# A change to a kernel

A Trainium2 kernel in raw Bass. Each change is traced through the code before it is run; then its result is given, and at the end why.

## The inputs

From the reference program:

~~~python
kernel_name = 'mk_seq_postln_d1_jaxref_r8_d91f28'
~~~

The reference program's inputs, by name, type and shape:

~~~text
L0_attn_x: float32 [8, 512, 256]
L0_attn_w_qkv: float32 [256, 768]
L0_attn_w_out: float32 [256, 256]
L0_ffn_gate_w: float32 [16, 256]
L0_ffn_gate_b: float32 [16]
L0_ffn_w1: float32 [16, 176, 256]
L0_ffn_b1: float32 [16, 176]
L0_ffn_w2: float32 [16, 256, 176]
L0_ffn_b2: float32 [16, 256]
L0_ffn_w3: float32 [16, 176, 256]
L0_ffn_b3: float32 [16, 176]
L0_ffn_ws1: float32 [352, 256]
L0_ffn_bs1: float32 [352]
L0_ffn_ws2: float32 [256, 352]
L0_ffn_bs2: float32 [256]
L0_ffn_ws3: float32 [352, 256]
L0_ffn_bs3: float32 [352]
~~~

## The kernel

This version passes the check below. Parts that the changes do not touch are left out, as marked.

~~~python
from contextlib import ExitStack
import numpy as np
import concourse.bass as bass
from concourse import mybir
P = 128
B, S, D = 8, 512, 256
HEADS, HD = 16, 16
E, H, HS, TOP_K = 16, 176, 352, 6
KD = D // P
QT = S // P
GH = 4
NG = HEADS // GH
SUBS = 8
STACK = 6 * HD
SHIFT_ROWS = 3
# ... lines 16 to 18 left out
T_ALL = B * S
# ... lines 20 to 35 left out
ST = 3
HALF = 2
HT_TOK = HALF * P
HALVES = T_ALL // HT_TOK
HC1 = 10
DEEP = 3
PART_ROOM = 13
T1 = ST * HC1
T_SH = ST * HALVES
# ... lines 45 to 127 left out
W_ORDER = (0, 1, 14, 2, 3, 4, 5, 6, 7, 8, 9, 10, 11, 12, 13, 15)
W_ITEM_AT = {2: 6, 3: 7, 6: 8, 9: 9, 12: 10, 14: 11, 17: 12, 18: 13, 20: 14}
W_LOAD_AT = {13: 12, 15: 13, 17: 14}
W_FRONT, W_ON_SP = max(W_ITEM_AT.values()) + 1, min(W_LOAD_AT.values())
LATE_W = W_ITEMS - W_FRONT
LATE_TURNS, END_TURNS, PE_TURNS = 4, 1, 2
LATE_FROM = (0, 19, 28, 37)
LATE_W_AT = {LATE_FROM[m] + 4 + half: (m, half) for m in range(LATE_W) for half in range(2)}
LATE_LOAD_AT = {LATE_FROM[m] + half: (m, half) for m in range(LATE_W) for half in range(2)}
LATE_CHECK = 4
ON_PE = UNROLL * PE_TURNS
BIAS_LOADS = 16
BIAS_LOAD_AT = {n + 3: n for n in range(BIAS_LOADS)}
END_LOADS = BLOCKS - LAST_BLOCKS - END_TURNS * UNROLL
END_LOAD_AT = {END_LOADS + n: n for n in range(ST + 1)}
END_SPLIT_AT = {END_LOADS + 7 + 2 * i: i for i in range(ST)}
assert END_LOADS >= 4 * (T_ALL // P)
assert (W_ORDER[W_FRONT - ST] - (E - TOP_K)) * T_ALL >= P * (ON_PE + LATE_CHECK)
assert all((e - (E - TOP_K)) * T_ALL >= P * (UNROLL * LATE_TURNS + LATE_CHECK) for e in W_ORDER[W_FRONT - ST + 1:])
# ... lines 147 to 153 stand in the diff
CLEARED, CONSTS = 11, 14
Y_PIECES = B - 1
Y_ROWS = P * -(-(T_ALL + P) // (P * Y_PIECES))
GAP, GAP2 = 352, 3672
def fills_of(g, s):
    done = sum(FILLS_OF_SUB[g][:s])
    return tuple(range(done, done + FILLS_OF_SUB[g][s]))
def key_of(stage, g=None):
    return [k for k in MISC if MISC[k] == stage and g in (None, k[0])][0]
def has(b, g, stage):
    first, last = isinstance(b, int) and b == 0, isinstance(b, int) and b == B - 1
    if first and stage in BATCH_BEFORE:
        return False
    return not (last and (stage in NEXT_BATCH or (stage == "m" and g == NG - 1)))
MISC_FIRST = [k for k in MISC if has(0, k[0], MISC[k])]
def fill_of(n, b=1):
    return n % 2, (b - 1) * (len(MISC) // 2) + (n + 1) // 2
def fill_no(b, key):
# ... lines 172 to 183 left out
def postln_layer(nc, xT, x, wqk, wv, wo, gw, gb, ws, we, be, b13, b2s, out):
# ... lines 185 to 192 left out
    def sb(name, shape, dt=fp32, where=ctx):
        return where.enter_context(nc.sbuf_tensor(name, shape, dt))
    def sa(name, shape, dt=fp32):
        return sb(name, shape, dt, phase_a)
    with ctx:
        x1_d = nc.dram_tensor("x1_d", (T_ALL + P, D), fp32).ap()
        z_d = nc.dram_tensor("z_d", (T_ALL + P, D), fp32).ap()
        y_d = nc.dram_tensor("y_d", (T_ALL + P, D), fp32).ap()
# ... lines 201 to 260 left out
        before = sa("before", [P, P], bf16)
# ... lines 262 to 295 left out
        hidden = [sb(f"hidden{n}", [P, HT_TOK]) for n in range(2)]
        h_hi = [sb(f"h_hi{n}", [P, HT_TOK], f32r) for n in range(2)]
        h_lo = [sb(f"h_lo{n}", [P, HT_TOK], f32r) for n in range(2)]
        X1T = [sb("x1T_0", [P, 2, KD, HT_TOK], f32r), sb("x1T_1", [P, 2, KD, HT_TOK], f32r, phase_s)]
# ... lines 300 to 304 left out
        x1T_raw = [sb(f"x1T_raw{n}", [P, KD, HT_TOK], where=phase_z) for n in range(2)]
        phase_z.close()
        y_sb = [sb(f"y_sb{n}", [P, D]) for n in range(4)]
        xb = [sb(f"xb{n}", [P, PAY]) for n in range(4)]
        sb("front_room", [P, PART_ROOM * W_E + W_COLS], where=phase_d)
        hidden.append(sb("hidden2", [P, HT_TOK], where=phase_d))
        h_hi.append(sb("h_hi2", [P, HT_TOK], f32r, phase_d))
        h_lo.append(sb("h_lo2", [P, HT_TOK], f32r, phase_d))
        phase_d.close()
        w_all = sb("we_hi_lo", [P, E, 2, W_COLS], f32r, phase_b)
        w_flat = w_all[:].rearrange("p e n c -> p (e n c)")
        phase_b.close()
        end_raw = sb("end_raw", [P, ST, 6 * P])
        w_end = sb("w_end", [P, ST, 2, 6, P], f32r)
        W_END = [w_end[:, :, n] for n in range(2)]
        X1T_END = [X1T[0], sb("x1T_end", [P, 2, KD, HT_TOK], f32r)]
        x1T_late = [sb(f"x1T_late{n}", [P, KD, HT_TOK]) for n in range(HALVES - HC1 - 1)]
        fin_x = [sb(f"fin_x{n}", [P, HALF, D]) for n in range(HALVES)]
        fin_z = [sb(f"fin_z{n}", [P, HALF, D]) for n in range(HALVES)]
        fin_y = [sb(f"fin_y{n}", [P, HALF, D]) for n in range(HALVES)]
        fin_stats = sb("fin_stats", [P, HALVES, HALF, 6])
        fin_mv = sb("fin_mv", [P, HALVES, HALF, 2])
# ... lines 327 to 332 stand in the diff
        ov = psum[:, 6, :]
        shared = [psum[:, n, :] for n in (3, 7)]
        shared_late = [psum[:, n, :] for n in (6, 7)]
        PROLOGUE_BANKS = [psum[:, n, :] for n in (2, 0, 1, 3, 6, 7)]
        uv_ps = [psum[:, n, :] for n in range(DEEP)]
        y_ps = [psum[:, 4 + n, :] for n in range(2)]
        late_ps = [psum[:, n, :] for n in (5, 4, 2, 3, 6, 7)]
        xt_ps = [psum[:, n, :] for n in (2, 6)]
        ht_ps = [psum[:, n, :] for n in (3, 7)]
        tables_ps = psum[:, 3, :]
        wqk_loaded = sem("wqk_loaded")
        w_loaded = sem("w_loaded")
        gw_loaded = sem("gw_loaded")
        xT_loaded = sem("xT_loaded")
        xres_loaded = sem("xres_loaded")
        cleared = sem("cleared")
        ones_set = sem("ones_set")
        consts = sem("consts")
        warm_set = sem("warm_set")
# ... lines 352 to 409 left out
        h_lo_done = sem("h_lo_done")
        down_done = sem("down_done")
# ... lines 412 to 437 left out
        fin_loaded = [sem(f"fin_loaded{n}") for n in range(HALVES)]
        fin_third_loaded = [sem(f"fin_third_loaded{n}") for n in range(HALVES)]
        fin_sum = sem("fin_sum")
# ... lines 441 to 457 left out
        def x1T_of(hc):
            return x1T_d[hc // 2, :, :, hc % 2 * HT_TOK:hc % 2 * HT_TOK + HT_TOK]
        def raw_x1T(hc):
            if hc < HC1 + 1:
                return x1T_raw[hc % 2], x1T_loaded[hc % 2], 16 * (hc // 2 + 1)
            return x1T_late[hc - HC1 - 1], late_loaded[hc - HC1 - 1], 16
        def x1T_at(hc):
            return (X1T if hc < HC1 + 1 else X1T_END)[hc % 2]
        def weights_at(T):
            return W if T < T1 else W_END
        def rows_of(flat, hc):
            rows = flat[hc * HT_TOK:hc * HT_TOK + HT_TOK]
            return rows.rearrange("(p q) d -> p q d", q=HALF)
        def in_order(src, dst, hc):
            return (src[:].rearrange("p k (t q) -> p k q t", q=HALF), dst.rearrange("p k (q t) -> p k q t", q=HALF))
        def split_x1_of(T):
            return T // ST + 1 if T % ST == 1 and T // ST + 1 < HALVES else None
        def tokens_of(rows, t):
            return rows[t * S:t * S + S].rearrange("(q p) d -> p q d", p=P)
# ... lines 477 to 479 left out
            return j0 + (k // UNROLL) * UNROLL, k % UNROLL
        def by_blocks(eng, body):
            for turn in range(LATE_TURNS):
                body(UNROLL * turn, turn == 0, False)
            with eng.Fori(0, BLOCKS // UNROLL - LATE_TURNS - END_TURNS) as turn:
                body(UNROLL * turn + LATE_TURNS * UNROLL, False, False)
            for turn in range(BLOCKS // UNROLL - END_TURNS, BLOCKS // UNROLL):
                body(UNROLL * turn, False, False)
            body(BLOCKS - LAST_BLOCKS, False, True)
        def adds_by_turns(eng, body):
            a_turn = 16 * (UNROLL // SUMS)
            for turn in range(LATE_TURNS):
                body(UNROLL * turn, a_turn * turn, turn == 0, False)
            with eng.Fori(0, BLOCKS // UNROLL - LATE_TURNS - END_TURNS) as turn:
                body(UNROLL * turn + LATE_TURNS * UNROLL, a_turn * turn + a_turn * LATE_TURNS, False, False)
            for turn in range(BLOCKS // UNROLL - END_TURNS, BLOCKS // UNROLL):
                body(UNROLL * turn, a_turn * turn, False, False)
            body(BLOCKS - LAST_BLOCKS, a_turn * (BLOCKS // UNROLL), False, True)
# ... lines 498 to 504 stand in the diff
            return y_ps[hc % 2] if hc < HC1 else late_ps[hc - HC1]
        def unit_rows(i, q):
            return fin_x[i][:, q, :] if i < HC1 else sum_of(i)[:, q * D:q * D + D]
        def units_before(m, late):
            return sum((i >= HC1) == late for i in FINAL_ORDER[:m])
        @block.sync
        def _(sp):
            sp.dma_start(wqk_raw, wqk).then_inc(wqk_loaded, 16)
            sp.dma_start(xT_raw[:], xT[0]).then_inc(xT_loaded, 16)
            sp.dma_start(wv_raw, wv).then_inc(w_loaded, 16)
            sp.dma_start(wo_raw, wo).then_inc(w_loaded, 16)
            sp.dma_start(gw_raw[:], gw).then_inc(gw_loaded, 16)
            sp.dma_start(gate_b[:], gb).then_inc(gw_loaded, 16)
            def load_stack(nb, par, half):
                stacks = ((stack_q[par], Q_BLOCKS), (stack_k[par], K_BLOCKS))
                for n, part in ((0, 0), (1, 0), (0, 1), (0, 2), (1, 1), (1, 2)):
                    tile = 2 * half + n
                    if nb == 0 and tile == K_BY_ACT and part == 0:
# ... lines 523 to 539 left out
            def set_third_sum(piece):
                rows = y_d[Y_ROWS * piece:min(Y_ROWS * piece + Y_ROWS, T_ALL + P)]
                sp.dma_start(rows.rearrange("(q p) d -> p q d", p=P),
                             pad_block[:, 0:D].unsqueeze(1).to_broadcast([P, rows.shape[0] // P, D])).then_inc(y_set, 16)
# ... lines 544 to 608 left out
            def store_pads():
# ... lines 610 to 612 left out
                for e in range(0, E, 4):
                    rows = nc.values_load_multi_w_load_instructions(
                        pad_rows[0:1, e:e + 4], engines=[mybir.EngineType.SP], min_val=0, max_val=UNUSED_ROW,
                        skip_runtime_bounds_check_because="an expert's rows end inside its region")[1]
                    for n, r in enumerate(rows):
# ... lines 618 to 624 left out
            def load_blocks(j0, first, last):
                rows = []
                for q in range(0, UNROLL, 4):
                    rows += nc.values_load_multi_w_load_instructions(
                        table[0:1, bass.ds(j0 + q, 4)], engines=[mybir.EngineType.SP], min_val=0,
                        max_val=UNUSED_ROW, skip_runtime_bounds_check_because="clamped to the unused row")[1]
                if first:
# ... lines 632 to 634 left out
                    sp.wait_ge(x1T_lo_done, HC1 + 1)
                for k in range(blocks_of(last)):
# ... lines 637 to 639 left out
                    sp.dma_start(xb[k % 4][:], xs_d[bass.ds(rows[k], P), :]).then_inc(xb_loaded[k % 4], 16)
            def load_final(i, src, dst):
                sp.dma_start(dst[i][:], rows_of(src, i)).then_inc((fin_third_loaded if src is y_d else fin_loaded)[i], 16)
            def store_final(k):
                i = FINAL_ORDER[k]
                sp.wait_ge(fin_done, k + 1)
                sp.dma_start(rows_of(out, i), fin_x[i][:]).then_inc(out_stored, 16)
# ... lines 647 to 656 left out
            late = T_ALL + P - HC1 * HT_TOK
            sp.dma_start(z_d[HC1 * HT_TOK:T_ALL + P].rearrange("(q p) d -> p q d", p=P),
# ... lines 659 to 672 left out
            for hc in range(HC1 + 2, HALVES):
                load_x1T(hc)
            for n, src, dst in ((0, x1_d, fin_x), (1, z_d, fin_z), (2, y_d, fin_y)):
                sp.wait_ge(added[n], 16 * ((BLOCKS + SUMS - 1 - n) // SUMS))
                for i in FINAL_ORDER[:FINAL_FIRST]:
                    load_final(i, src, dst)
            for i in FINAL_ORDER[FINAL_FIRST:]:
                load_final(i, x1_d, fin_x)
                load_final(i, z_d, fin_z)
                load_final(i, y_d, fin_y)
            for k in range(HALVES):
                store_final(k)
            sp.wait_ge(out_stored, 16 * HALVES)
        @block.tensor
        def _(pe):
# ... lines 688 to 698 left out
            def scores_for_max(G, par, g, f):
# ... lines 700 to 705 left out
                for i, h in enumerate(heads):
                    head = GH * g + h
                    nc.tensor.matmul(sm[bank][:, i * width:(i + 1) * width],
                                     stack_q[par][0:STACK, head, qt * P:qt * P + P],
                                     stack_k[par][0:STACK, head, 0:width], start=i == 0, stop=False,
                                     skip_group_check=True)
                n_heads = len(heads)
                diagonal = sm[bank][:, 0:n_heads * width].rearrange("p (h k) -> p h k", h=n_heads)[:, :, width - P:width]
                nc.tensor.matmul(diagonal, ident_bf[:], causal[:].unsqueeze(1).to_broadcast([P, n_heads, P]),
                                 start=False, stop=True, skip_group_check=True).then_inc(sm_full, 1)
            def scores(G, par, g, s):
                for f in PROB_FILLS_OF_SUB[s]:
# ... lines 718 to 722 left out
                    for i, h in enumerate(heads):
# ... lines 724 to 729 left out
            def attend(G, par, g, kt):
# ... lines 731 to 733 left out
                for j in range(GH):
                    last = nc.tensor.matmul(ov[32 * j:32 * j + 32, kt * P:S], values[par][:, kt, GH * g + j, :],
                                            probs[kt][:, j, :], start=kt == 0, stop=kt == QT - 1,
                                            skip_group_check=True)
# ... lines 738 to 780 left out
            def rank(misc, full, t):
                pe.wait_ge(router_step, STEPS_R * (t + 1))
                nc.tensor.matmul(misc[:, 0:QT * E], before[:], chosen[:].rearrange("p q e -> p (q e)"), start=True,
                                 stop=False, skip_group_check=True)
                for qt in range(QT):
                    if qt < QT - 1:
                        nc.tensor.matmul(misc[:, (qt + 1) * E:QT * E], ones_bf[:],
                                         chosen[:, qt, :].unsqueeze(1).to_broadcast([P, QT - 1 - qt, E]),
                                         start=False, stop=False, skip_group_check=True)
                    last = nc.tensor.matmul(misc[:, QT * E:QT * E + E], ones_bf[:], chosen[:, qt, :], start=False,
                                            stop=qt == QT - 1, skip_group_check=True)
                last.then_inc(full, 1)
            def misc_stage(b, g, stage, bank, tp=0):
# ... lines 794 to 796 left out
                elif stage[0] == "v":
                    project_v(misc, full, int(stage[1]))
                elif stage == "m":
                    transpose_max(misc, full, 4 * b + (g + 1), (g + 1) % 2)
                elif stage[0] == "t":
# ... lines 802 to 804 left out
                elif stage[0] == "p":
                    project_out(misc, full, b - 1, int(stage[1]))
                elif stage[0] == "x":
# ... lines 808 to 810 left out
                elif stage == "r":
# ... lines 812 to 818 left out
            def iteration(b, par):
                whole = isinstance(b, int)
                for g in range(NG):
# ... lines 822 to 826 left out
                    for s in range(SUBS):
                        stage = MISC.get((g, s))
                        for step in PE_ORDER[g][s]:
# ... lines 830 to 834 left out
                            elif step in "FG":
# ... lines 836 to 848 left out
                            elif step == "M" and stage in NEXT_BATCH:
# ... lines 850 to 852 left out
            for n, stage in enumerate(PROLOGUE[:-1]):
# ... lines 854 to 858 left out
            warm_up(KEEP_WARM, sm[-1])
            pe.wait_ge(stack_loaded[0], 192)
            for G in range(2):
                for f in range(FILLS):
                    scores_for_max(G, 0, G, f)
                    if (G, f) == (1, 1):
                        for bank in range(2):
                            pe.wait_ge(misc_free[bank], 3)
                        transpose_max(*fill(fill_of(len(PROLOGUE))), 0, 0)
            pe.wait_ge(ones_set, 2)
            pe.wait_ge(w_lo_done, 4)
            for b in range(B):
                iteration(b, b % 2)
            def epilogue(t):
                if t == 0:
                    for kt in (1, 2, 3):
                        attend(NG * B - 1, LAST % 2, NG - 1, kt)
                if t == ROWS_TILE:
                    transpose_out(NG * B - 1)
# ... lines 878 to 884 stand in the diff
                    pe.wait_ge(end_lo, t + 1)
                if t == 0:
                    pe.wait_ge(x1T_lo_done, hc + 1)
                if T in (T1, T1 + 1):
                    pe.wait_ge(hb_done, BLOCKS - 1 + T - T1)
                elif T >= T1:
                    pe.wait_ge(hidden_done, T - 1)
                elif T >= DEEP:
                    pe.wait_ge(hidden_done, T - DEEP + 1)
                src = x1T_at(hc)
                for i in range(2):
                    last = three_pass(uv_ps[n][:, i * HT_TOK:(i + 1) * HT_TOK],
                                      lambda a, k: weights_at(T)[a][:, t, 2 * i + k, :],
                                      lambda b, k: src[:, b, k, :])
                last.then_inc(uv_tile_full, 1)
            def shared_down(T):
                t, hc, n = T % ST, T // ST, deep_of(T)
                pe.wait_ge(h_lo_done, T + 1)
                if t == 0 and hc in (HC1, HC1 + 1):
                    pe.wait_ge(y_out, BLOCKS - 1 + hc - HC1)
                elif t == 0 and 2 <= hc < HC1:
                    pe.wait_ge(z_done, hc - 1)
                for j in range(HALF):
                    for m, (a, b) in enumerate(PARTS3):
# ... lines 909 to 924 stand in the diff
                nc.tensor.transpose(tables_ps[0:4, 0:P], of_block[:], ident[:])
                for q in range(2):
                    last = nc.tensor.matmul(tables_ps[:, P + q * P:2 * P + q * P],
                                            expert_of[:, q:q + 1].to_broadcast([P, P]), ident[:], start=True, stop=True)
                last.then_inc(blocks_full, 1)
            def x_rows(j0, k):
                pe.wait_ge(xb_loaded[k % 4], 4 * j0 + 16 * (k // 4 + 1))
                for d in range(KD):
                    last = nc.tensor.transpose(xt_ps[k % 2][:, d * P:d * P + P], xb[k % 4][:, d * P:d * P + P], ident[:])
                last.then_inc(xt_full, 1)
            def block_up(j0, k, e, at, first):
                uv = uv_ps[k % 2][:, 0:UP]
                if not (first and k < 2):
                    pe.wait_ge(hb_done, j0 + (k - 1))
                pe.wait_ge(x_lo_done, j0 + (k + 1))
                on_pe = isinstance(j0, int) and j0 < ON_PE
                if not on_pe:
                    pe.wait_ge(seeded, j0 + (k + 1 - ON_PE))
# ... lines 943 to 945 left out
                for d in range(KD):
                    for a, b in PARTS3:
                        last = nc.tensor.matmul(uv, (xb_hi, xb_lo)[a][k % 2][:, d, :],
                                                w_flat[:, bass.ds(at + b * W_COLS + d * UP, UP)],
                                                start=False, stop=d == KD - 1 and (a, b) == PARTS3[-1],
                                                skip_group_check=not on_pe)
                last.then_inc(uv_full, 1)
            def block_hT(j0, k, early):
# ... lines 954 to 956 left out
                elif k == 0:
# ... lines 958 to 961 left out
            def block_down(j0, k, at, early):
# ... lines 963 to 965 left out
                elif k == 0:
                    pe.wait_ge(z_done, HC1)
# ... lines 968 to 1016 left out
            for T in range(T1):
                shared_up(T)
                if T >= DEEP:
                    shared_down(T - DEEP)
                epilogue(T)
                if T == TABLE_TILES[2]:
                    block_tables()
            for T in range(T1 - DEEP, T1):
                shared_down(T)
            expert_nos = tables[:, 2:4, :].rearrange("o q j -> o (q j)")
            pe.wait_ge(bias_step, 8)
            next_four = [nc.alloc_registers(f"next_four{n}", engines=[mybir.EngineType.PE]) for n in range(4)]
            two_before = [nc.alloc_registers(f"two_before{n}", engines=[mybir.EngineType.PE]) for n in range(2)]
            pe.wait_ge(tables_loaded, 64)
            pe.wait_ge(wt_lo, W_FRONT)
            for k in range(2):
                x_rows(0, k)
            by_blocks(pe, blocks)
            earlier = [nc.snap(r, min_val=0, max_val=W_E * (E - 1)) for r in two_before]
            end, k = BLOCKS - LAST_BLOCKS, LAST_BLOCKS - 1
            shared_up(T1)
            block_hT(end, k, False)
            block_down(end, k - 1, earlier[0], False)
            shared_up(T1 + 1)
# ... lines 1041 to 1055 stand in the diff
                return nc.scalar.activation(dst, src, ACT.Copy, scale=scale)
            def probabilities(G, fills):
                for f in fills:
                    kt, heads = PROB_FILLS[f]
                    n, width = len(heads), S - kt * P
                    act.wait_ge(st_full, SF * G + (f + 1))
                    if not (isinstance(G, int) and G == 0):
                        act.wait_ge(pv_done, 4 * G + (kt - 3))
                    nc.scalar.activation(probs[kt][:, heads[0]:heads[0] + n, :],
                                         st[f % ST_BANKS][:, 0:n * width].rearrange("p (h t) -> p h t", h=n),
                                         ACT.Exp).then_inc(exp_done, 1)
            def split_w(i):
                e = W_ORDER[i - ST] if i >= ST else None
                if e == AFTER_SCORES:
                    act.wait_ge(st_full, SF * NG * B)
                if e == AFTER_ATTEND:
                    act.wait_ge(pv_done, 4 * NG * B)
                if e == AFTER_ROUTER:
                    act.wait_ge(router_step, STEPS_R * B)
# ... lines 1075 to 1086 left out
            def misc_stage(b, g, stage, no, misc=None):
# ... lines 1088 to 1092 left out
                if misc is None:
# ... lines 1094 to 1104 left out
                elif stage[0] == "v":
# ... lines 1106 to 1108 left out
                elif stage == "m":
# ... lines 1110 to 1116 left out
                elif stage[0] == "t":
# ... lines 1118 to 1121 left out
                elif stage[0] == "x":
# ... lines 1123 to 1136 left out
            def split_x1(hc):
                src, loaded, value = raw_x1T(hc)
                act.wait_ge(loaded, value)
                if hc >= 2 and hc != HC1 + 1:
# ... lines 1141 to 1173 left out
            for n, stage in enumerate(PROLOGUE[:-1]):
                misc_stage(-1, 0, stage, fill_of(n + 1), PROLOGUE_BANKS[n])
                if n == K_BY_ACT:
                    bank, count = fill_of(n + 1)
                    act.wait_ge(misc_free[bank], count)
                    for j in range(len(K_BLOCKS)):
                        if K_BLOCKS[j] == 0:
                            act.dma_start(stack_k[0][j:STACK:STACK // HD, 0:HEADS // 2, :],
                                          parts[1][0][:, 0, :]).then_inc(stack_loaded[0], 16)
            split_x(1)
            misc_stage(-1, 3, "m", fill_of(len(PROLOGUE)))
            act.wait_ge(w_lo_done, 4)
            for b in range(B):
                iteration(b, b % 2)
            def epilogue(t):
                if t == ROWS_TILE - 1:
                    read_attn(NG * B - 1)
                for stage in EPILOGUE_AT.get(t, ()):
                    no = epilogue_fill(stage)
                    misc_stage(B, 0, stage, no, shared_late[no[0]])
# ... lines 1194 to 1210 stand in the diff
                act.wait_ge(xt_full, j0 + (k + 1))
                if not (early and k < 2):
                    act.wait_ge(uv_full, j0 + (k - 1))
                copy(xb_hi[k % 2][:], xt_ps[k % 2][:, 0:D].rearrange("p (d t) -> p d t", d=KD)).then_inc(x_hi_done, 1)
            def high_h(j0, k, early):
                act.wait_ge(ht_full, j0 + (k + 1))
                if not (early and k < 2):
                    act.wait_ge(y_full, j0 + (k - 1))
                copy(hb_hi[k % 2][:], ht_ps[k % 2][:, 0:D].rearrange("p (d t) -> p d t", d=KD)).then_inc(hb_hi_done, 1)
            def block_silu(j0, k, early):
                act.wait_ge(uv_full, j0 + (k + 1))
                if not (early and k < 2):
                    act.wait_ge(ht_full, j0 + (k - 1))
                nc.scalar.activation(hb[k % 2][:, 0:H], uv_ps[k % 2][:, 0:H], ACT.Silu).then_inc(silu_done, 1)
            def seed_biases(j0, k, e):
                act.wait_ge(hb_done, j0 + (k + 1))
                copy(uv_ps[k % 2][:, 0:UP], bias_tab[:, bass.ds(e * UP, UP)]).then_inc(seeded, 1)
            def split_end_w(i):
                act.wait_ge(end_loaded, 16 * ST)
                copy(W_END[0][:, i], end_raw[:, i].rearrange("p (s n) -> p s n", s=6)).then_inc(end_hi, 1)
            def weigh(j0, k, adds, early):
# ... lines 1232 to 1235 left out
                elif k == 0:
                    for n in range(2):
                        act.wait_ge(z_stored[n], 16 * (HC1 // 2))
# ... lines 1239 to 1242 left out
            def load_late_w(m, half):
                if m == 0:
                    act.wait_ge(down_done, T1)
# ... lines 1246 to 1249 left out
            def load_biases(n):
                rows = be.rearrange("(n e) u -> n (e u)", n=BIAS_LOADS)
                size = E // BIAS_LOADS * UP
                act.dma_start(bias_tab[:, n * size:n * size + size],
                              rows[n:n + 1, :].to_broadcast([P, size])).then_inc(tab_loaded, 16)
            def load_end(n):
                if n < ST:
                    act.dma_start(end_raw[:, n], ws[n]).then_inc(end_loaded, 16)
                else:
                    act.dma_start(x1T_late[0][:], x1T_of(HC1 + 1)).then_inc(late_loaded[0], 16)
# ... lines 1260 to 1276 left out
            def blocks(j0, adds, first, last):
# ... lines 1278 to 1280 left out
                for k in range(blocks_of(last)):
                    if k in seeds and k not in experts:
# ... lines 1283 to 1286 left out
                        experts.update({group + n: r for n, r in enumerate(loaded)})
# ... lines 1288 to 1308 left out
            def normalized(m):
                i = FINAL_ORDER[m]
                act.wait_ge(fin_shift_done, [first <= m for first, _ in FINAL_GROUPS].count(True))
                for q in range(HALF):
                    last = nc.scalar.activation(fin_x[i][:, q, :], unit_rows(i, q), ACT.Identity,
# ... lines 1314 to 1331 left out
            for T in range(T1):
# ... lines 1333 to 1337 left out
                if T % ST == ST - 1 and T // ST + 3 < HC1 + 1:
# ... lines 1339 to 1341 left out
                if split_x1_of(T) is not None:
# ... lines 1343 to 1352 left out
            high(T1 - 1)
            store_z(HC1 - 2)
            store_z(HC1 - 1)
# ... lines 1356 to 1364 left out
            silu(T1)
            high_h(end, k, False)
            weigh(end, k - 1, adds, False)
            silu(T1 + 1)
            high(T1)
            split_x1(HC1 + 1)
            weigh(end, k, adds, False)
            for T in range(T1 + 2, T_SH):
                silu(T)
                high(T - 1)
                if split_x1_of(T) is not None:
                    split_x1(split_x1_of(T))
                if T >= FINAL_FROM + NORMALIZED_BEHIND:
                    normalized(T - FINAL_FROM - NORMALIZED_BEHIND)
            high(T_SH - 1)
            for m in range(T_SH - FINAL_FROM - NORMALIZED_BEHIND, HALVES):
                normalized(m)
        @block.vector
        def _(dve):
# ... lines 1384 to 1446 left out
            def split_shift(G, gpar, no, step):
# ... lines 1448 to 1451 left out
                elif step == 1:
# ... lines 1453 to 1457 left out
            def rows_recip(G):
                dve.wait_ge(rows_full, G + 1)
                rows = ov.rearrange("p (q h c) -> p q h c", q=QT, h=GH)
                nc.vector.reciprocal(recip[:], rows[:, :, :, HD]).then_inc(recip_done, 1)
            def norm_rows(G, g):
                dve.wait_ge(recip_done, G + 1)
                rows = ov.rearrange("p (q h c) -> p q h c", q=QT, h=GH)
                dst = attn[:, :, g * GH * HD:(g + 1) * GH * HD]
                nc.vector.tensor_tensor(dst.rearrange("p q (h d) -> p q h d", h=GH), rows[:, :, :, 0:HD],
                                        recip[:].unsqueeze(3).to_broadcast([P, QT, GH, HD]),
                                        ALU.mult).then_inc(rows_used, 1)
            def route(t, tp, no, part):
                base = STEPS_R * t
                if part == 0:
                    dve.wait_ge(misc_full[no[0]], no[1])
                    rows = banks_of(t + 1)[no[0]][:, 0:2 * E * QT].rearrange("p (q e) -> p q e", q=QT)
                    nc.vector.tensor_copy(logit_lo[:], rows[:, :, E:2 * E]).then_inc(router_step, 1)
                    dve.wait_ge(router_step, base + 1)
                    nc.vector.tensor_tensor(logits[:], rows[:, :, 0:E], logit_lo[:], ALU.add).then_inc(
                        misc_free[no[0]], 1)
                elif part == 1:
# ... lines 1479 to 1483 left out
                elif part == 2:
# ... lines 1485 to 1491 left out
                elif part == 3:
# ... lines 1493 to 1639 left out
            def ones(n):
                rows = stack_k[n][STACK:STACK + SHIFT_ROWS, :, :].rearrange("p h t -> p (h t)").bitcast(fp32)
                nc.vector.memset(rows, TWO_ONES).then_inc(ones_set, 1)
# ... lines 1643 to 1646 left out
            for n, ((hi, lo), raw, names) in enumerate(
# ... lines 1648 to 1655 left out
                        xT_lo_done, 1)
            dve.wait_ge(w_hi_done, 4)
            nc.vector.tensor_tensor(GW[:, :, E:2 * E], gw_raw[:], GW[:, :, 0:E].bitcast(fp32),
                                    ALU.subtract).then_inc(w_lo_done, 1)
            ones(1)
            for tile in range(4):
                rest_of(0, tile, fill_of(tile + 1))
                dve.wait_ge(rest_done, tile + 1)
                nc.vector.tensor_copy(parts[tile % 2][1][:, tile // 2, :], rest[:, tile % 2, :]).then_inc(
                    part_m_done, 1)
            dve.wait_ge(consts, CONSTS)
            for G in range(2):
                for f in range(FILLS):
                    maxima(G, G, f, G)
                    if (G, f) == (1, 2):
                        for part in range(3):
                            split_shift(0, 0, fill_of(len(PROLOGUE)), part)
            for b in range(B):
                iteration(b, b % 2)
# ... lines 1675 to 1681 stand in the diff
                dve.wait_ge(h_hi_done, T + 1)
                n = deep_of(T)
                nc.vector.tensor_tensor(h_lo[n][:], hidden[n][:], h_hi[n][:].bitcast(fp32),
                                        ALU.subtract).then_inc(h_lo_done, 1)
            def shared_out(hc):
                dve.wait_ge(down_done, ST * (hc + 1))
                if hc >= 2:
                    dve.wait_ge(z_stored[hc % 2], 16 * (hc // 2))
                nc.vector.tensor_tensor(z_sb[hc % 2][:], y_ps[hc % 2].rearrange("p (q d) -> p q d", q=HALF),
                                        b2_rows[:].unsqueeze(1).to_broadcast([P, HALF, D]), ALU.add).then_inc(z_done, 1)
            def low_x(j0, k, early):
                dve.wait_ge(x_hi_done, j0 + (k + 1))
                nc.vector.tensor_tensor(xb_lo[k % 2][:], xt_ps[k % 2][:, 0:D].rearrange("p (d t) -> p d t", d=KD),
                                        xb_hi[k % 2][:].bitcast(fp32), ALU.subtract).then_inc(x_lo_done, 1)
            def low_h(j0, k):
                dve.wait_ge(hb_hi_done, j0 + (k + 1))
                nc.vector.tensor_tensor(hb_lo[k % 2][:], ht_ps[k % 2][:, 0:P], hb_hi[k % 2][:, 0, :].bitcast(fp32),
                                        ALU.subtract)
                nc.vector.tensor_tensor(hb_hi[k % 2][PACK:PACK + HR, 1, :], ht_ps[k % 2][0:HR, P:2 * P],
# ... lines 1701 to 1707 left out
            def block_hide(j0, k):
                dve.wait_ge(silu_done, j0 + (k + 1))
                nc.vector.tensor_tensor(hb[k % 2][:, 0:H], uv_ps[k % 2][:, H:2 * H], hb[k % 2][:, 0:H], ALU.mult).then_inc(
# ... lines 1711 to 1722 left out
                for k in range(blocks_of(last)):
                    block_hide(j0, k)
                    if not (first and k < 1):
                        low_h(*moved(j0, k - 1))
                    if not (last and k >= LAST_BLOCKS - 2):
                        low_x(*moved(j0, k + 2), first)
                        weights_of(*moved(j0, k + 2))
                    if isinstance(j0, int) and j0 + k in LATE_W_AT:
                        split_late_w(*LATE_W_AT[j0 + k])
                    if isinstance(j0, int) and j0 + k in END_SPLIT_AT:
                        low_end_w(END_SPLIT_AT[j0 + k])
            def final_stats(m):
                i = FINAL_ORDER[m]
                if i < HC1:
                    early = units_before(m, False) + 1
                    dve.wait_ge(fin_sum, early)
                    dve.wait_ge(fin_third_loaded[i], 16)
                    nc.vector.tensor_tensor(fin_x[i][:], fin_x[i][:], fin_y[i][:], ALU.add).then_inc(fin_third, 1)
# ... lines 1741 to 1746 stand in the diff
                dve.wait_ge(fin_stats_done, m + 1)
                settle(dve, passed_dve)
                for q in range(HALF):
                    last = nc.vector.bn_aggr(fin_mv[:, m, q, :], fin_stats[:, m, q, :])
                last.then_inc(fin_mv_done, 1)
                for first, end in FINAL_GROUPS:
                    if m == end - 1:
                        units = slice(first, end)
                        dve.wait_ge(fin_mv_done, m + 1)
                        nc.vector.tensor_scalar(fin_var[:, units, :], fin_mv[:, units, :, 1], EPS, None,
                                                ALU.add).then_inc(fin_var_done, 1)
            def final_shift(k):
                units = slice(*FINAL_GROUPS[k])
                dve.wait_ge(fin_rstd_done, k + 1)
                nc.vector.scalar_tensor_tensor(fin_shift[:, units, :], fin_mv[:, units, :, 0], -1.0,
                                               fin_rstd[:, units, :], ALU.mult, ALU.mult).then_inc(fin_shift_done, 1)
            def low_t(stage):
                no, k = epilogue_fill(stage), int(stage[1])
# ... lines 1765 to 1767 left out
            for T in range(T1):
# ... lines 1769 to 1779 left out
                if split_x1_of(T) is not None:
# ... lines 1781 to 1787 left out
            low(T1 - 1)
            shared_out(HC1 - 2)
            shared_out(HC1 - 1)
            for k in range(2):
                low_x(0, k, True)
                weights_of(0, k)
            by_blocks(dve, blocks)
            end, k = BLOCKS - LAST_BLOCKS, LAST_BLOCKS - 1
            hide(T1)
            low_h(end, k)
            hide(T1 + 1)
            low(T1)
            low_x1(HC1 + 1)
            for T in range(T1 + 2, FINAL_FROM + HALVES):
                if T < T_SH:
                    hide(T)
                if T - 1 < DVE_LOW_UP_TO:
                    low(T - 1)
                if T < T_SH and split_x1_of(T) is not None:
                    low_x1(split_x1_of(T))
                m = T - FINAL_FROM
                for k, (_, end) in enumerate(FINAL_GROUPS):
                    if m == end + 1:
                        final_shift(k)
                if m >= 0:
                    final_stats(m)
            final_shift(len(FINAL_GROUPS) - 1)
        @block.gpsimd
        def _(pool):
            def mask(G, kt):
                pool.wait_ge(exp_done, SF * G + (4, 8, 10, 12)[kt])
                settle(pool, passed_pool)
                diag = probs[kt][:, :, 0:P]
                nc.gpsimd.affine_select(out=diag, in_=diag, pattern=[[0, GH], [1, P]], compare_op=ALU.is_ge,
                                        fill=0.0, base=0, channel_multiplier=-1).then_inc(mask_done, 1)
            def split_x(nb):
                pool.wait_ge(xT_hi_done, nb + 1)
                nc.gpsimd.tensor_tensor(XT[1][:], xT_raw[:], XT[0][:].bitcast(fp32), ALU.subtract).then_inc(
                    xT_lo_done, 1)
            def misc_stage(b, g, stage, no):
                t = b - 1
                if stage[0] in "tx":
                    k = int(stage[1])
                    pool.wait_ge(misc_free[no[0]], no[1])
                    nc.gpsimd.tensor_tensor(t_lo[:, k, :], t_raw[:, k, :], t_hi[:, k, :].bitcast(fp32),
                                            ALU.subtract).then_inc(t_lo_done, 1)
            def last_part(nb, tile):
                part, half = parts[tile % 2], tile // 2
                pool.wait_ge(part_m_done, 4 * nb + (tile + 1))
# ... lines 1837 to 1869 left out
            def split_bias(step, masks):
# ... lines 1871 to 1877 left out
                elif step == 1:
                    nc.gpsimd.tensor_tensor(rest_rows, raw, bias_parts[:], ALU.subtract).then_inc(bias_step, 1)
                elif step == 2:
                    nc.gpsimd.tensor_copy(bias_parts[32:64, :], bias_rest[32:64, 0:UP]).then_inc(bias_step, 1)
                elif step == 3:
                    nc.gpsimd.tensor_copy(bias_parts[64:96, :], bias_rest[64:96, 0:UP]).then_inc(bias_step, 1)
                elif step == 4:
                    nc.gpsimd.tensor_tensor(bias_raw[64:96, 0:UP], bias_rest[64:96, 0:UP], bias_parts[64:96, :],
                                            ALU.subtract).then_inc(bias_step, 1)
                elif step == 5:
                    nc.gpsimd.tensor_copy(bias_parts[64:96, :], bias_raw[64:96, 0:UP]).then_inc(bias_step, 1)
                elif step == 6:
# ... lines 1890 to 1940 left out
            def low(T):
                pool.wait_ge(h_hi_done, T + 1)
                n = deep_of(T)
                nc.gpsimd.tensor_tensor(h_lo[n][:], hidden[n][:], h_hi[n][:].bitcast(fp32),
                                        ALU.subtract).then_inc(h_lo_done, 1)
# ... lines 1946 to 1952 left out
            def add_rows(j0, k, adds, early):
# ... lines 1954 to 1956 left out
                elif k == 0:
                    pool.wait_ge(x1_stored, STORED * (B + 1))
                    pool.wait_ge(z_set, 32)
                elif k == 1:
                    for n in range(2):
                        pool.wait_ge(z_stored[n], 16 * (HC1 // 2))
# ... lines 1963 to 1971 left out
            def final_sum(m):
                i = FINAL_ORDER[m]
                pool.wait_ge(fin_loaded[i], 32)
                nc.gpsimd.tensor_tensor(fin_x[i][:], fin_x[i][:], fin_z[i][:], ALU.add).then_inc(fin_sum, 1)
            for n in range(sum(SCATTERS_LAST.values()), SCATTERS):
                scatter(LAST - 2, LAST % 2, n)
            for n in range(SCATTERS):
                if n == SCATTERS_UP_TO_INVERSE:
                    inverse_std(ln_step, rstd_step, LAST)
                if 5 * n >= 12:
                    pool.wait_ge(uv_tile_full, 5 * n // 12)
                scatter(LAST - 1, 1 - LAST % 2, n)
            for n in range(SCATTERS):
                pool.wait_ge(uv_tile_full, SCATTERS_FROM + 2 * n // 3)
                scatter(LAST, LAST % 2, n)
            bias_rows()
            adds_by_turns(pool, blocks)
            def final_inverse(k):
                first, end = FINAL_GROUPS[k]
                units = slice(first, end)
                pool.wait_ge(fin_var_done, k + 1)
                nc.gpsimd.tensor_tensor(fin_rstd[:, units, :], fin_var[:, units, :],
                                        half_neg[:, 0:HALF * (end - first)].rearrange("p (m q) -> p m q", q=HALF),
                                        ALU.pow).then_inc(fin_rstd_done, 1)
            for T in range(FINAL_FROM, FINAL_FROM + HALVES):
                m = T - FINAL_FROM
                if DVE_LOW_UP_TO <= T < T_SH:
                    low(T)
                if m == 0:
                    final_sum(0)
                    final_sum(1)
# ... lines 2003 to 2009 stand in the diff
    f = {k: np.asarray(v) for k, v in i.items()}
    x = f["L0_attn_x"]
    wqkv = f["L0_attn_w_qkv"].reshape(KD, P, 3, 2, HEADS // 2, HD)
    wqk = wqkv[:, :, 0:2].transpose(1, 0, 3, 2, 5, 4).reshape(P, KD * 4 * P)
    wv = f["L0_attn_w_qkv"].reshape(KD, P, 3, D)[:, :, 2].transpose(1, 0, 2).reshape(P, KD * D)
    ws = np.zeros((ST, P, 6, P), np.float32)
    b13 = np.zeros((P, 2, ST), np.float32)
    padded = np.zeros((ST * P, D), np.float32)
    for n, (w, bias) in enumerate((("L0_ffn_ws1", "L0_ffn_bs1"), ("L0_ffn_ws3", "L0_ffn_bs3"))):
        padded[0:HS] = f[w]
        ws[:, :, 2 * n:2 * n + 2, :] = padded.reshape(ST, P, KD, P).transpose(0, 3, 2, 1)
        column = np.zeros(ST * P, np.float32)
        column[0:HS] = f[bias]
        b13[:, n, :] = column.reshape(ST, P).T
    padded[0:HS] = f["L0_ffn_ws2"].T
    ws[:, :, 4:6, :] = padded.reshape(ST, P, KD, P)
    we = np.zeros((E, P, W_COLS), np.float32)
    for n, name in enumerate(("L0_ffn_w1", "L0_ffn_w3")):
# ... lines 2028 to 2062 left out
~~~

## The check

Each version is built for the chip and then run in the instruction-level simulator with its race detector on. The run must end, and the outputs must be finite and agree with the reference within bounds. A version can fail by a data race, a semaphore race, a deadlock, NaN or inf, wrong values, a read of memory that it has not written, or a refusal by the build. The simulator fills memory that was never written with NaN and refuses most reads of bytes that still belong to an earlier tile.

## Change 1, to the kernel above

~~~diff
--- before.py
+++ after.py
@@ -147,7 +147,8 @@
 AFTER_SCORES, AFTER_ATTEND, AFTER_ROUTER, AFTER_RANK, AFTER_TABLES, AFTER_SCATTER = 2, 5, 9, 12, 13, 15
 FINAL_ORDER = (0, 1, 2, 3, 10, 4, 5, 11, 6, 7, 12, 8, 9, 13, 14, 15)
 FINAL_FIRST = 2
-FINAL_GROUPS = ((0, 4), (4, 8), (8, 12), (12, 14), (14, 16))
+FINAL_GROUPS = ((0, 4), (4, 8), (8, 12), (12, 14), (14, 15), (15, 16))
+SUMMED_FROM = HALVES - DEEP
 NORMALIZED_BEHIND = 6
 FINAL_FROM, DVE_LOW_UP_TO = T1 + 6, T1 + 9
 SPLIT_FIRST_X1_AT = (3, 4)
@@ -327,6 +328,9 @@
         fin_var = sb("fin_var", [P, HALVES, HALF])
         fin_rstd = sb("fin_rstd", [P, HALVES, HALF])
         fin_shift = sb("fin_shift", [P, HALVES, HALF])
+        hidden.append(sb("hidden_end", [P, HT_TOK]))
+        h_hi.append(sb("h_hi_end", [P, HT_TOK], f32r))
+        h_lo.append(sb("h_lo_end", [P, HT_TOK], f32r))
         psum = ctx.enter_context(nc.psum_tensor("psum", [P, 8, S], fp32))
         st = [psum[:, n, :] for n in range(ST_BANKS)]
         sm = [psum[:, n, :] for n in (2, 4, 5)]
@@ -498,7 +502,9 @@
         def blocks_of(last):
             return LAST_BLOCKS if last else UNROLL
         def deep_of(T):
-            return T % DEEP if T < T1 else bank_of(T)
+            return T % DEEP if T < T1 else (0, 1, DEEP)[T % DEEP]
+        def uv_of(T):
+            return deep_of(T) if T < T1 else bank_of(T)
         def bank_of(T):
             return (T + (T >= T1)) % 2
         def sum_of(hc):
@@ -878,7 +884,7 @@
                 for stage in EPILOGUE_AT.get(t, ()):
                     misc_stage(B, 0, stage, fill(epilogue_fill(stage), shared_late), LAST % 2)
             def shared_up(T):
-                t, hc, n = T % ST, T // ST, deep_of(T)
+                t, hc, n = T % ST, T // ST, uv_of(T)
                 if T < ST:
                     pe.wait_ge(wt_lo, t + 1)
                 if T1 <= T < T1 + ST:
@@ -909,16 +915,20 @@
                         last = nc.tensor.matmul(
                             sum_of(hc)[:, j * D:j * D + D], (h_hi, h_lo)[a][n][:, j * P:j * P + P],
                             weights_at(T)[b][:, t, 4:6, :].rearrange("p d n -> p (d n)"),
-                            start=t == 0 and j == 0 and m == 0, stop=hc < HC1 and t == ST - 1 and m == 2, skip_group_check=True)
+                            start=t == 0 and j == 0 and m == 0,
+                            stop=(hc < HC1 or hc == HALVES - 1) and t == ST - 1 and m == 2, skip_group_check=True)
                 last.then_inc(down_done, 1)
             def add_sums(m):
                 i = FINAL_ORDER[m]
                 pe.wait_ge(fin_third_loaded[i], 16)
-                pe.wait_ge(fin_loaded[i], 32)
+                if m < SUMMED_FROM:
+                    pe.wait_ge(fin_loaded[i], 32)
+                else:
+                    pe.wait_ge(fin_sum, HC1 + m - SUMMED_FROM + 1)
                 for q in range(HALF):
-                    for n, rows in enumerate((fin_x, fin_z, fin_y)):
+                    for rows in (fin_x, fin_z, fin_y) if m < SUMMED_FROM else (fin_x, fin_y):
                         last = nc.tensor.matmul(sum_of(i)[:, q * D:q * D + D], ident[:], rows[i][:, q, :], start=False,
-                                                stop=n == 2, skip_group_check=True)
+                                                stop=rows is fin_y and m < HALVES - 1, skip_group_check=True)
                 last.then_inc(fin_banked, 1)
             def block_tables():
                 pe.wait_ge(table_step, TABLE_STEPS)
@@ -1041,15 +1051,14 @@
             block_down(end, k, earlier[1], False)
             for T in range(T1 + 2, T_SH):
                 shared_up(T)
-                shared_down(T - 2)
+                if T >= T1 + DEEP:
+                    shared_down(T - DEEP)
                 m = T - FINAL_FROM
                 if m >= 0 and FINAL_ORDER[m] >= HC1:
                     add_sums(m)
-            shared_down(T_SH - 2)
-            shared_down(T_SH - 1)
-            for m in range(T_SH - FINAL_FROM, HALVES):
-                if FINAL_ORDER[m] >= HC1:
-                    add_sums(m)
+            for n in range(DEEP):
+                add_sums(SUMMED_FROM + n)
+                shared_down(T_SH - DEEP + n)
         @block.scalar
         def _(act):
             def copy(dst, src, scale=1.0):
@@ -1194,17 +1203,13 @@
             def silu(T):
                 n = deep_of(T)
                 act.wait_ge(uv_tile_full, T + 1)
-                if T >= T1:
-                    act.wait_ge(h_lo_done, T - 1)
-                elif T >= DEEP:
+                if T >= DEEP:
                     act.wait_ge(h_lo_done, T - DEEP + 1)
-                nc.scalar.activation(hidden[n][:], uv_ps[n][:, 0:HT_TOK], ACT.Silu,
+                nc.scalar.activation(hidden[n][:], uv_ps[uv_of(T)][:, 0:HT_TOK], ACT.Silu,
                                      bias=bias[:, 0, T % ST:T % ST + 1]).then_inc(gated_done, 1)
             def high(T):
                 act.wait_ge(hidden_done, T + 1)
-                if T >= T1:
-                    act.wait_ge(down_done, T - 1)
-                elif T >= DEEP:
+                if T >= DEEP:
                     act.wait_ge(down_done, T - DEEP + 1)
                 copy(h_hi[deep_of(T)][:], hidden[deep_of(T)][:]).then_inc(h_hi_done, 1)
             def high_x(j0, k, early):
@@ -1675,7 +1680,7 @@
             def hide(T):
                 n = deep_of(T)
                 dve.wait_ge(gated_done, T + 1)
-                nc.vector.scalar_tensor_tensor(hidden[n][:], uv_ps[n][:, HT_TOK:2 * HT_TOK],
+                nc.vector.scalar_tensor_tensor(hidden[n][:], uv_ps[uv_of(T)][:, HT_TOK:2 * HT_TOK],
                                                bias[:, 1, T % ST:T % ST + 1], hidden[n][:], ALU.add,
                                                ALU.mult).then_inc(hidden_done, 1)
             def low(T):
@@ -1741,6 +1746,8 @@
                     dve.wait_ge(fin_third, early)
                 else:
                     dve.wait_ge(fin_banked, units_before(m, True) + 1)
+                    if i == HALVES - 1:
+                        dve.wait_ge(down_done, T_SH)
                 for q in range(HALF):
                     last = nc.vector.bn_stats(fin_stats[:, m, q, :], unit_rows(i, q))
                 last.then_inc(fin_stats_done, 1)
@@ -2003,7 +2010,7 @@
                 for k, (_, end) in enumerate(FINAL_GROUPS):
                     if m == end:
                         final_inverse(k)
-                if m + 2 < HALVES and FINAL_ORDER[m + 2] < HC1:
+                if m + 2 < HALVES and (FINAL_ORDER[m + 2] < HC1 or m + 2 >= SUMMED_FROM):
                     final_sum(m + 2)
             final_inverse(len(FINAL_GROUPS) - 1)
 def laid_out(i):
~~~

### Trace

1. Hunks in order.
   - `FINAL_GROUPS` splits its last group into `(14, 15), (15, 16)`, making six. `SUMMED_FROM` = 16 − 3 = 13.
   - New SBUF tiles `hidden_end`, `h_hi_end`, `h_lo_end` are appended at list index 3.
   - `deep_of` for T ≥ 30 becomes `(0, 1, 3)[T % 3]`. `uv_of` keeps the two-bank PSUM choice.
   - `shared_up` takes its bank from `uv_of`.
   - `shared_down` stops the group for unit 15, and `add_sums` from m = 13 uses `fin_sum` and two operands.
   - The PE tail runs `shared_down(T - DEEP)`, then interleaves `add_sums` and `shared_down`.
   - ACT `silu` waits for `h_lo_done` T−2 and `high` for `down_done` T−2, each one less than before in the late phase.
   - `hide` reads `uv_ps[uv_of(T)]`.
   - `final_stats` for unit 15 adds a wait for `down_done` 48.
   - Pool's `final_sum` also runs for m + 2 ≥ 13.

2. Constants: HALVES = 16, HC1 = 10, T1 = 30, T_SH = 48, FINAL_FROM = 36, DVE_LOW_UP_TO = 39.

3. New tiles: is index 3 the appended one? The lists start with two entries, `hidden2` is index 2, and `hidden_end` is index 3. The slots for T = 30..35 are 0, 1, 3, 0, 1, 3. The tiles are 1 KiB each per partition and lie after `phase_b.close()`, so they may share bytes with `w_all`. The first write is `silu(32)`, which waits for `uv_tile_full` 33. PE issues `shared_up(32)` after `block_down(end, k, ...)`, and the Trainium skill's TensorE page states that matmuls complete in program order, so the weight reads are over. `high(32)` and `low(32)` come later in the chain. This closes. W_COLS is left out, so no space total can be formed; growth is 3 KiB.

4. PSUM up banks: T ≥ 32 waits `hidden_done` T−1, so `hide(T-2)` has read bank (T+1) % 2. Late sum banks are 5, 4, 2, 3, 6, 7, disjoint from banks 0 and 1. No conflict arises here.

5. Ring reuse: `silu(33)` rewrites slot 0, last used by T = 30, and waits `h_lo_done` 31, which by count is `low(30)`. `high(33)` waits `down_done` 31, which is `shared_down(30)`. The distances are right, provided each `h_lo_done` value identifies its T.

6. Does it? Two engines increment `h_lo_done`. DVE runs `if T - 1 < DVE_LOW_UP_TO: low(T - 1)`, so its last is `low(38)`, in trip T = 39. Pool runs `if DVE_LOW_UP_TO <= T < T_SH: low(T)`, beginning with `low(39)`. The question is whether `low(38)` is ordered before `low(39)`.
   - Pool `low(39)` waits `h_hi_done` 40, which is ACT's `high(39)`, issued in trip 40 after `silu(40)`.
   - Before the change `silu(40)` waited `h_lo_done` 39, so DVE's `low(38)` had finished before `high(39)` and hence before `low(39)`.
   - Now `silu(40)` waits only for 40 − 2 = 38, which is `low(37)`.
   - `high(39)` waits `down_done` 37, which is `shared_down(36)`, whose wait is `h_lo_done` 37.
   - `high(39)` also waits `hidden_done` 40, which is `hide(39)`. DVE issues `hide(39)` just before `low(38)`, so it says nothing about `low(38)`.
   - `silu(40)` needs `uv_tile_full` 41; `shared_up(40)` waits `hidden_done` 39, and earlier PE work has reached only `shared_down(36)`.
   - ACT's `normalized` calls start at T = 42. Pool's earlier `final_sum` calls wait only for `fin_loaded`.

   No printed path joins `low(38)` to `low(39)`.

7. Consequence: `shared_down(38)` waits `h_lo_done` 39, and `silu(41)` waits 41 − 2 = 39. That value can be reached by 38 increments plus DVE's `low(38)`, or plus Pool's `low(39)`. In the second case PE reads `h_lo[3]` (38 % 3 = 2) while DVE is writing it. The architecture page of the Trainium skill says that engines run in parallel and synchronize only through semaphores, so nothing else supplies the order. This is a semaphore race, with a possible data race behind it.

8. PE tail: after T = 47 `shared_down(44)` is done. The order is `add_sums(13)`, down 45, `add_sums(14)`, down 46, `add_sums(15)`, down 47. Units 13 and 14 finished at T = 41 and 44. Bank 7 is started by down 45 (t = 0), before `add_sums(15)` adds with start=False. The last stop is down 47, and `final_stats` waits `down_done` 48 for it. Accumulation order closes.

9. `fin_sum` counts: the units below HC1 give 10. Pool then sums m = 13, 14, 15, giving 11, 12, 13, which match `HC1 + m - SUMMED_FROM + 1`. Could Pool block first? `low(47)` precedes `final_sum(13)` and needs `high(47)`, which waits `down_done` 45; PE has issued `shared_down(44)` before `add_sums(13)`. No cycle.

10. Six groups, each needing inverse and shift. Pool calls `final_inverse(k)` when `m == end`: ends 4, 8, 12, 14, 15 are hit, and the sixth follows the loop. DVE calls `final_shift(k)` when `m == end + 1`: m = 5, 9, 13, 15 give k = 0..3. For k = 4, end = 15 needs m = 16, but the loop `range(T1 + 2, FINAL_FROM + HALVES)` ends at m = 15. After it only `final_shift(len(FINAL_GROUPS) - 1)`, k = 5, runs.
   `fin_shift_done` therefore reaches 5. `normalized(15)` counts firsts 0, 4, 8, 12, 14, 15, so it waits for 6 for ever, and `store_final` with `fin_done` 16 waits behind it. This is a certain failure, at the very end. `normalized(14)` would also use an unwritten `fin_shift` entry if k = 5 released it.

11. Ranking: step 10 is unavoidable if the run gets that far. Step 6's missing order is also a property of the code rather than of one schedule: no synchronization orders the two increments even if they happen to land in sequence. It is met around T = 39 to 41, before units 14 and 15 are normalized. With the race detector on, the forecast is a report on `h_lo_done` first; a detector that missed it would leave step 10's fault.

Verdict before the run: it fails with a semaphore race (chance of passing: 3 in 100).

### Result

The version failed with a semaphore race.

~~~text
SemaphoreRace: PE (I-12665) waits for semaphore $178 h_lo_done >= 39, which can be met by DVE (I-19520) (incremented it to 39) and also by Pool (I-21435) (incremented it to 40): on hardware the wait may pass after either.
~~~

## Trying a fix

Steps 6 and 7 found this: PE's wait for `h_lo_done` 39 may count DVE's `low(38)` or Pool's `low(39)`. The repair orders Pool's first increment behind DVE's last. Step 10's missing `final_shift(4)` is a separate fault, mended in the same patch.

~~~diff
--- before.py
+++ after.py
@@ -1819,4 +1819,5 @@
                 if m >= 0:
                     final_stats(m)
+            final_shift(len(FINAL_GROUPS) - 2)
             final_shift(len(FINAL_GROUPS) - 1)
         @block.gpsimd
@@ -1948,4 +1949,6 @@
             def low(T):
                 pool.wait_ge(h_hi_done, T + 1)
+                if T == DVE_LOW_UP_TO:
+                    pool.wait_ge(h_lo_done, T)
                 n = deep_of(T)
                 nc.gpsimd.tensor_tensor(h_lo[n][:], hidden[n][:], h_hi[n][:].bitcast(fp32),
~~~

Pool's first increment now comes after the 39 that DVE's `low(38)` completes, so it follows everything PE's wait counts. DVE reaches `low(38)` with only `final_sum(0)` to `final_sum(2)` needed from Pool, all issued earlier, so no cycle forms. Shifts 0 to 3 run in the loop and 4 and 5 after it, which gives `fin_shift_done` 6. The main risk is a hazard of the new tiles or the reordered tail in left-out lines. Chance of passing: 84 in 100.

The patched version passed the check.

The run confirms that both patched places together pass the check; the patched version was not run on a chip. Neither hunk was tested alone, and the fault of step 10 was never observed. The patch cures the order fault. It gives up only the freedom of Pool's `low(39)` to run before DVE's `low(38)`, a freedom that the kernel before the change did not have either. The three-slot ring, the new groups and the interleaved tail all stay.

## Why change 1 failed

The message names two increments that may meet one wait. An increment that a wait does not count is safe when it is ordered after the wait or after the increments that the wait counts; Pool's was ordered after neither. What protected these lines before the change was the count in `silu`: `silu(40)` waited for 39, ACT issued `high(39)` after it, and Pool's `low(39)` waits for that. With `act.wait_ge(h_lo_done, T - DEEP + 1)` the count is 38, and that order is gone.

A chip could be harmed (not run): the Trainium skill's architecture page says that engines synchronize only through semaphores. If Pool counted first, PE could read `h_lo[3]` and `silu(41)` could overwrite `hidden[3]` before `low(38)` had finished.

The trace in hindsight. Steps 6 and 7 hold, and so does step 10's missing `final_shift(4)`, and the message settles the doubt in step 11 about which failure is met first.

Step 10's second fault is real by the code, though no run showed it: the loop reaches k = 0 to 3 and the line after it k = 5, giving five increments against a wait for 6. The patched version adds k = 4 through `final_shift(len(FINAL_GROUPS) - 2)`. Step 3 could form no space total, as W_COLS is left out; the failing version was built and run far enough to report the race, and the patched version passed, so the 3 KiB fit.

To carry over. When a change loosens a wait, check whether that wait also ordered a handover between two engines that increment one semaphore. Name, for the new engine's first increment, the line that keeps it behind the old engine's last increment, or behind each wait that counts that last increment; either order is enough.
